# A change to a kernel

A Trainium2 kernel in raw Bass. Each change is traced through the code before it is run; then its result is given, and at the end why.

## The inputs

From the reference program:

~~~python
kernel_name = 'mk_xattn_ffn_d2_seqx_r8_34bc14'
~~~

The reference program's inputs, by name, type and shape:

~~~text
x: float32 [1, 1024, 128]
ctx_1024: float32 [1, 6404, 128]
mask_BxS2_ik0: int32 [1, 6404]
L0_xattn_Wq: float32 [128, 128]
L0_xattn_bq: float32 [128]
L0_xattn_Wk: float32 [128, 128]
L0_xattn_bk: float32 [128]
L0_xattn_Wv: float32 [128, 128]
L0_xattn_bv: float32 [128]
L0_ffn_norm_scale: float32 [128]
L0_ffn_wg: float32 [128, 16]
L0_ffn_bg: float32 [16]
L0_ffn_w1: float32 [16, 128, 256]
L0_ffn_b1: float32 [16, 256]
L0_ffn_w2: float32 [16, 128, 128]
L0_ffn_b2: float32 [16, 128]
L1_xattn_ln_l_w: float32 [128]
L1_xattn_ln_l_b: float32 [128]
L1_xattn_ln_c_w: float32 [128]
L1_xattn_ln_c_b: float32 [128]
L1_xattn_Wq: float32 [128, 1024]
L1_xattn_Wkv: float32 [128, 2048]
L1_xattn_Wo: float32 [1024, 128]
L1_xattn_bo: float32 [128]
L1_ffn_Wg: float32 [128, 8]
L1_ffn_We: float32 [8, 128, 128]
~~~

## The kernel

This version passes the check below. Parts that the changes do not touch are left out, as marked.

~~~python
import math
from contextlib import ExitStack
import concourse.bass as bass
from concourse import mybir
F32 = mybir.dt.float32
F16 = mybir.dt.float16
BF16 = mybir.dt.bfloat16
I32 = mybir.dt.int32
ALU = mybir.AluOpType
ACT = mybir.ActivationFunctionType
AX = mybir.AxisListType
P = 128
SQ = 1024
QT = SQ // P
SK = 6404
KT = -(-SK // P)
KC = -(-SK // 512)
KT4 = 4 * KC
KPAD = KT4 * P
LAST = SK - (KT - 1) * P
D = 128
H = 16
W0 = 8
QUADS = H // 4
D1 = 64
VW = 2 * D1 + 1
# ... lines 27 to 29 left out
E0 = 16
TOP0 = 4
E1 = 8
TOP1 = 2
EPS = 1e-5
LIMIT = 7.0
ALPHA = 1.702
MASKED = -10000.0
NO_KEY = -30000.0
CLIP = 11.0
SA = 16.0
SW = 256.0
SCORE = SA * SA
MASK_ROW = 24
MAX_ROW = 25
EXP_HI = math.exp(CLIP + SHIFT1)
EXP_LO = math.exp(-CLIP + SHIFT1)
WINDOW = 4
SPREAD = -MASKED - 200.0
ENTRY_SPREAD = 0.98 * SPREAD / 2 * SCORE / W0
C_ID = 0
C_ROWSEL = C_ID + P
C_NLOW_K = C_ROWSEL + 4
C_NLOW_Q = C_NLOW_K + 1
C_ADD_K = C_NLOW_Q + 1
C_ADD_Q = C_ADD_K + 1
C_MASKROW = C_ADD_Q + 1
C_TRI = C_MASKROW
C_LN = C_TRI + E0 * E0
C_VROW = C_LN + 4
C_N = C_VROW + 1
EW = 3 * P + 2
EWBUF = 4
COPIED = 3
ARENA = 39984
W1_AT = 18240
PROJ = 3 * KC + 2
AHEAD = 3
def build(nc, x, ctx, ctx_t, mask, consts, mask_sel, w0, b0, bv0, norm_scale, wg0, bg0, ew0, b2,
          ln1, w1, wo, bo, wg1, we1, out):
    with ExitStack() as stack:
        def sb(name, shape, dt):
            return stack.enter_context(nc.sbuf_tensor(name, shape, dt))
        def psum(name, shape, dt):
            return stack.enter_context(nc.psum_tensor(name, shape, dt))
        def sem(name):
            return stack.enter_context(nc.semaphore(name))
# ... lines 77 to 80 left out
        xres = sb("xres", [P, QT, D], F32)
# ... lines 82 to 85 left out
            def __init__(self, of, at=0):
                self.of, self.at = of, at
            def take(self, n, dt=F32):
                words = n if dt in (F32, I32) else -(-n // 2)
                v = self.of[:, self.at:self.at + words]
                self.at += words
                return v if dt == F32 else v.bitcast(dt)
# ... lines 93 to 135 left out
        ewb = r.take(EWBUF * EW).rearrange("p (b n) -> p b n", b=EWBUF)
        fab = r.take(7 * SQ)
        fa, fb, fsig = ([fab[:, (2 * i + j) * SQ:(2 * i + j + 1) * SQ] for j in range(2)] for i in range(3))
        fs = fab[:, 6 * SQ:7 * SQ]
        xn = r.take(QT * D).rearrange("p (t d) -> p t d", d=D)
        gT = r.take(SQ)[0:E0, :]
        b2s = r.take(D)[0:E0, :]
# ... lines 143 to 155 left out
        xT1 = r.take(SQ)
# ... lines 157 to 196 left out
        gate = r.take(QT * E0).rearrange("p (t e) -> p t e", e=E0)
        lg = r.take(QT * E0).rearrange("p (t e) -> p t e", e=E0)
        rank = r.take(QT * E0).rearrange("p (t e) -> p t e", e=E0)
# ... lines 200 to 205 left out
        gate1 = r.take(QT * E1).rearrange("p (t e) -> p t e", e=E1)
# ... lines 207 to 215 left out
        ident = cst[:, C_ID:C_ID + P]
        def rowsel(j):
            return cst[:, C_ROWSEL + j:C_ROWSEL + j + 1]
        S = psum("S", [P, 2, SQ], F32)
        A = psum("A", [P, 4, 512], F32)
        S4 = S[:, :, :].rearrange("p b (c n) -> p (b c) n", n=512)
        T4 = A[:, :, :]
        M4 = [S4[:, 0:2, :], S4[:, 2:4, :], T4[:, 0:2, :], T4[:, 2:4, :]]
# ... lines 224 to 236 left out
        dve_step = sem("dve_step")
# ... lines 238 to 291 left out
        gmax_done = sem("gmax_done")
        gexp_done = sem("gexp_done")
        gates_ready = sem("gates_ready")
        gateT_ready = sem("gateT_ready")
        gateT_copied = sem("gateT_copied")
        b2_ready = sem("b2_ready")
        ffn_base = sem("ffn_base")
        h_ready = sem("h_ready")
        a_raw = sem("a_raw")
        a_ready = sem("a_ready")
        b_ready = sem("b_ready")
        h_read = sem("h_read")
        sig_ready = sem("sig_ready")
        glu_done = sem("glu_done")
        s_ready = sem("s_ready")
        y_ready = sem("y_ready")
        y_added = sem("y_added")
# ... lines 309 to 312 left out
        ex1_ready = sem("ex1_ready")
        ex1_added = sem("ex1_added")
        out_ready = sem("out_ready")
        attn0_done = sem("attn0_done")
        PIECE = KPAD // 4
        block = stack.enter_context(nc.Block())
        @block.sync
        def _(sp):
            sp.dma_start(cst[:, :], consts).then_inc(ld_cst, 16)
            sp.dma_start(xres[:, :, :], x.rearrange("(t p) d -> p t d", p=P)).then_inc(ld_x, 16)
            full = (KT - 1) * P
            sp.dma_start(c_raw[:, 0:KT - 1, :], ctx[0:full, :].rearrange("(t p) d -> p t d", p=P)).then_inc(ld_ctx, 16)
# ... lines 325 to 329 left out
            for b in range(EWBUF):
                sp.dma_start(ewb[:, b, :], ew0[b, :, :]).then_inc(ld_ew[b], 16)
            sp.dma_start(w1f, w1).then_inc(ld_w1, 16)
            sp.dma_start(ln1s, ln1).then_inc(ld_w1, 16)
            with sp.Fori(0, E0 // EWBUF - 1) as i:
                for b in range(EWBUF):
                    sp.wait_ge(y_ready, EWBUF * i + b + 1)
                    sp.dma_start(ewb[:, b, :], ew0[EWBUF * i + EWBUF + b, :, :]).then_inc(ld_ew[b], 16)
            sp.wait_ge(w1_split, 1)
            for dst, src in ((wos, wo), (we1s, we1), (bo1, bo), (wg1s, wg1)):
                sp.dma_start(dst, src).then_inc(ld_end, 16)
            sp.wait_ge(out_ready, 1)
            sp.dma_start(out.rearrange("(t p) d -> p t d", p=P), xres[:, :, :]).then_inc(stored, 16)
            sp.wait_ge(stored, 16)
        @block.gpsimd
        def _(pool):
            steps = [0]
            def step(ins):
                steps[0] += 1
                ins.then_inc(pool_step, 1)
                pool.wait_ge(pool_step, steps[0])
            nc.gpsimd.memset(c_raw[:, KT - 1:KT4, :], 0.0).then_inc(raw_zeroed, 1)
            pool.sem_inc(cn_done, 2)
            def cn_low(c, b):
                n = bass.ds(512 * c, 512)
                pool.wait_ge(yf_ready, c + 3)
                pool.wait_ge(cn_done, c + 2)
                nc.gpsimd.tensor_tensor(cn_lo[:, n], yf[:, b, :], cn_hi[:, n], ALU.subtract).then_inc(cn_done, 1)
# ... lines 358 to 367 left out
            def low(n, o, f, h):
                pool.wait_ge(proj_done, n + 3)
                pool.wait_ge(proj_read, n + 2)
                nc.gpsimd.tensor_tensor(o, f, h, ALU.subtract).then_inc(proj_done, 1)
# ... lines 372 to 427 left out
        def act_sqrt(act, n, std, var):
            act.wait_ge(var_ready, n)
            nc.scalar.activation(std, var, ACT.Sqrt).then_inc(std_ready, 1)
        @block.scalar
        def _(act):
# ... lines 433 to 436 left out
            act.wait_ge(hatT_ready, 1)
            nc.scalar.activation(xT_hi, S[:, 0, :], ACT.Copy, scale=SA).then_inc(hatT_copied, 1)
            act.wait_ge(ld_ctx_t, 16)
            for i in range(4):
                nc.scalar.activation(cT_hi[:, i * PIECE:(i + 1) * PIECE], cT[:, i * PIECE:(i + 1) * PIECE],
                                     ACT.Copy, scale=SA).then_inc(cT_hi_ready, 1)
            act_sqrt(act, 2, cstd, cvar)
            act.sem_inc(yf_ready, 2)
            def scaled(c, b):
                act.wait_ge(tr_done, c + 3)
                act.wait_ge(cn_done, c + 1)
                nc.scalar.activation(cn_hi[:, bass.ds(512 * c, 512)], S4[:, b, :], ACT.Identity, bias=ln1c[:, 3:4],
                                     scale=ln1c[:, 2:3])
                nc.scalar.activation(yf[:, b, :], S4[:, b, :], ACT.Identity, bias=ln1c[:, 3:4],
                                     scale=ln1c[:, 2:3]).then_inc(yf_ready, 1)
            with act.Fori(0, KC // 2) as i:
                for b in range(2):
                    scaled(2 * i + b, b)
            scaled(KC - 1, 0)
            for g in range(QUADS):
# ... lines 457 to 459 left out
                nc.scalar.activation(probs[:, g % 2, :], S[:, g % 2, :], ACT.Identity, bias=qkcol[:, g:g + 1],
                                     scale=SA / (SA * SW * math.sqrt(W0))).then_inc(q0_f, 1)
            act.sem_inc(k0_f, 4)
            act.sem_inc(exp_done[0], 2)
            def attention0(C0, NC):
                with act.Fori(0, NC) as c:
                    for g in range(QUADS):
                        act.wait_ge(k0_psum, 4 * c + g + 1)
                        act.wait_ge(k0_done, 4 * c + g + 1)
                        nc.scalar.activation(kf[:, g, :], S4[:, g, :], ACT.Identity, bias=qkcol[:, QUADS + g:QUADS + g + 1],
                                             scale=1.0 / SW).then_inc(k0_f, 1)
                    for u in range(4):
                        act.wait_ge(v0_psum, 4 * c + u + 1)
                        nc.scalar.activation(v0[:, 4 * (C0 + c) + u, :, W0:2 * W0],
                                             T4[:, u, 0:D].rearrange("p (h w) -> p h w", w=W0),
                                             ACT.Copy, scale=1.0 / SW).then_inc(v0_hi, 1)
                nc.scalar.preload_act_table(ACT.Exp)
                act.sem_inc(mx_copied, COPIED)
                def copied(h, c, k, dst):
                    act.wait_ge(mx_psum, (h * NC + c) * 4 + k + 1)
                    nc.scalar.activation(dst[:, k, :], M4[k].rearrange("p m n -> p (m n)"), ACT.Copy,
                                         scale=1.0 / SCORE).then_inc(mx_copied, 1)
                with act.Fori(0, H // 2) as pair:
                    for a in range(2):
# ... lines 484 to 492 left out
                def exps0(h, c):
                    for u in range(4):
                        g = 4 * (h * NC + c) + u
                        act.wait_ge(scores_ready[0], g + 1)
                        act.wait_ge(pv_done[0], g + 1)
                        nc.scalar.activation(probs0[u], S[:, u % 2, :], ACT.Exp, scale=1.0 / SCORE)\
                            .then_inc(exp_done[0], 1)
                def copy_sums0(h, a):
                    act.wait_ge(pv_done[0], (h + 1) * (4 * NC) + 4)
                    nc.scalar.copy(sums0[:, bass.ds(QT * VW0 * h, QT * VW0)], T4[:, a, 0:QT * VW0])\
                        .then_inc(sums0_copied, 1)
                def head0(h, a, last_head=False):
                    with act.Fori(1, NC) as c:
                        exps0(h, c)
                    if not last_head:
                        exps0(h + 1, 0)
                    copy_sums0(h, a)
                exps0(0, 0)
                with act.Fori(0, H // 2 - 1) as pair:
                    for a in range(2):
                        head0(2 * pair + a, a)
                head0(H - 2, 0)
                head0(H - 1, 1, last_head=True)
            act.wait_ge(q0_done, QUADS)
            act.wait_ge(window_ready, 1)
            with act.If(act.value_load(window[0:1, :], min_val=0, max_val=1) > 0):
                attention0(KC - WINDOW, WINDOW)
            with act.Else():
                attention0(0, KC)
            act_sqrt(act, 3, xstd, xvar)
            act_sqrt(act, 4, xstd, xvar)
            act.wait_ge(hatT_ready, 2)
            nc.scalar.copy(fT, S[:, 0, :]).then_inc(hatT_copied, 1)
            act.wait_ge(gmax_done, 1)
            nc.scalar.activation(gate[:, :, :], lg[:, :, :], ACT.Exp).then_inc(gexp_done, 1)
            act.wait_ge(gateT_ready, 1)
            nc.scalar.copy(gT, S[0:E0, 0, :]).then_inc(gateT_copied, 1)
            nc.scalar.preload_act_table(ACT.Sigmoid)
            with act.Fori(0, E0 // EWBUF) as i:
                for b in range(EWBUF):
                    e = EWBUF * i + b
                    act.wait_ge(h_ready, e + 1)
                    act.wait_ge(glu_done, e + 1)
                    nc.scalar.activation(fa[b % 2], S[:, 0, :], ACT.Identity, bias=ewb[:, b, 3 * P:3 * P + 1])\
                        .then_inc(a_raw, 1)
                    act.wait_ge(s_ready, e + 1)
                    nc.scalar.activation(fb[b % 2], S[:, 1, :], ACT.Identity, bias=ewb[:, b, 3 * P + 1:3 * P + 2])\
                        .then_inc(h_read, 1)
                    act.wait_ge(a_ready, e + 1)
                    nc.scalar.activation(fsig[b % 2], fa[b % 2], ACT.Sigmoid, scale=ALPHA).then_inc(sig_ready, 1)
            act_sqrt(act, 5, xstd, xvar)
            act_sqrt(act, 6, xstd, xvar)
            act.wait_ge(hatT_ready, 3)
            nc.scalar.activation(probs[:, 0, :], S[:, 0, :], ACT.Identity, bias=ln1c[:, 1:2],
                                 scale=ln1c[:, 0:1]).then_inc(latf_ready, 1)
            nc.scalar.preload_act_table(ACT.Exp)
            def evacuate(n, out_hi, scale, width, at):
                act.wait_ge(proj_psum, n + 1)
                src = T4[:, 3, 0:width]
                f = proj_f.rearrange("p b n -> p (b n)")[:, at:at + width]
                nc.scalar.activation(out_hi, src if len(out_hi.shape) == 2 else src.rearrange(
                    "p (t w) -> p t w", w=D1), ACT.Copy, scale=scale).then_inc(proj_hi, 1)
                nc.scalar.activation(f, src, ACT.Copy, scale=scale).then_inc(proj_read, 1)
            def k1_slot(n, c, half, b):
                act.wait_ge(proj_done, n + 3 - half)
                evacuate(n, k1[:, b, bass.ds(512 * c + 256 * half, 256)], 1.0 / SW, 256, 256 * half)
            def v1_slot(n, c, b, last):
                act.wait_ge(proj_done, n + 1)
# ... lines 561 to 564 left out
                o = v1[b]
                nc.scalar.activation(o[:, 4 * c:4 * c + 2, D1:2 * D1], T4[:, 3, 0:2 * D1].rearrange(
                    "p (t w) -> p t w", w=D1), ACT.Copy, scale=1.0 / SW)
                nc.scalar.activation(o[0:LAST, 4 * c + 2, D1:2 * D1], T4[0:LAST, 3, 2 * D1:3 * D1], ACT.Copy,
                                     scale=1.0 / SW).then_inc(proj_hi, 1)
                nc.scalar.activation(proj_f[:, 2, 0:3 * D1], T4[:, 3, 0:3 * D1], ACT.Copy,
                                     scale=1.0 / SW).then_inc(proj_read, 1)
            def q1_slot(n, half, b):
                act.wait_ge(proj_done, n + 3)
                evacuate(n, q1_hi[:, b, half * 512:half * 512 + 512], 1.0 / SW, 512, 0)
            def slots1(h, b, c, u, first=None, last=False):
                n = h * PROJ + 3 * c + (2 if first is None else first)
                if u < 2:
                    k1_slot(n + u, c, u, b)
                elif u == 2:
                    v1_slot(n + 2, c, b, last)
                elif first is not None:
                    q1_slot(n + 3, first, b)
            def exp1(g, u):
                act.wait_ge(scores_ready[1], g + 1)
                act.wait_ge(pv_done[1], g + 1)
                nc.scalar.activation(probs1[u % 4], S[:, u % 2, :], ACT.Exp, bias=shift1,
                                     scale=1.0 / (SCORE * math.sqrt(D1))).then_inc(exp_done[1], 1)
            def copy_sums(h):
                act.wait_ge(pv_done[1], (h + 1) * KT4 + 4)
                act.wait_ge(head_done, h + 1)
                for k in range(3):
                    q = slice(3 * k, min(3 * k + 3, QT))
                    w = (q.stop - q.start) * VW
                    last = nc.scalar.copy(acc_f[:, q, :], T4[:, k, 0:w].rearrange("p (q w) -> p q w", w=VW))
                last.then_inc(acc_copied, 1)
            def head1(h, hb, first_head=False, last_head=False):
                def chunk(c, first=None, last=False):
                    for u in range(4):
                        if first == 0 and u == 0 and not first_head:
                            copy_sums(h - 1)
                        if not last_head:
                            slots1(h + 1, 1 - hb, c, u, first, last)
                        if not (last and last_head and u >= 4 - AHEAD):
                            exp1(h * KT4 + 4 * c + u + AHEAD, u + AHEAD)
# ... lines 605 to 649 left out
            for c in range(8):
                act.wait_ge(oT_ready, c + 1)
                nc.scalar.copy(oT[:, c, :], S[:, c % 2, :]).then_inc(oT_copied, 1)
            act_sqrt(act, 7, xstd, xvar)
            act.wait_ge(hatT_ready, 4)
            nc.scalar.copy(xT1, S[:, 0, :]).then_inc(hatT_copied, 1)
            act.wait_ge(gmax_done, 2)
            nc.scalar.activation(gate1[:, :, :], lg1[:, :, :], ACT.Exp).then_inc(gexp_done, 1)
        @block.tensor
        def _(pe):
            def transposes(n, src, dst):
                pe.wait_ge(hat_ready, n)
                for t in range(QT):
                    last = nc.tensor.transpose(dst[:, t * P:(t + 1) * P], src[:, t, :], ident)
                last.then_inc(hatT_ready, 1)
            def split_product(o, l_hi, l_lo, r_hi, r_lo, **kw):
                nc.tensor.matmul(o, l_hi, r_hi, start=True, stop=False, **kw)
                nc.tensor.matmul(o, l_lo, r_hi, start=False, stop=False, **kw)
                return nc.tensor.matmul(o, l_hi, r_lo, start=False, stop=True, **kw)
# ... lines 669 to 672 left out
            def ctx_transposes(c, b):
                pe.wait_ge(xb_ready, c + 1)
                pe.wait_ge(yf_ready, c + 1)
                for u in range(4):
                    last = nc.tensor.transpose(S4[:, b, u * P:(u + 1) * P], xb[:, b, u * P:(u + 1) * P], ident)
                last.then_inc(tr_done, 1)
# ... lines 679 to 694 left out
            def hi(p, q):
                return p[:, q * P:(q + 1) * P].bitcast(BF16)[:, 1::2]
# ... lines 697 to 700 left out
            def attention0(C0, NC):
# ... lines 702 to 739 left out
                def scores0(g, u, quad, h, t):
                    pe.wait_ge(exp_done[0], g + 1)
                    for half in range(2):
                        last = nc.tensor.matmul(S[:, u % 2, half * 512:half * 512 + 512], ks[:, quad, bass.ds(P * t, P)],
                                                qz[:, h, half * 512:half * 512 + 512], start=True, stop=True)
                    last.then_inc(scores_ready[0], 1)
                def pv0(g, u, h, t, a):
                    pe.wait_ge(low_ready[0], g + 1)
                    for q in range(QT):
                        o = T4[:, a, q * VW0:(q + 1) * VW0]
                        nc.tensor.matmul(o, hi(probs0[u], q), v0[:, t, h, 0:VW0], start=False, stop=False,
                                         skip_group_check=True)
                        last = nc.tensor.matmul(o[:, W0:VW0], plow0[u % 2][:, q * P:(q + 1) * P], v0[:, t, h, W0:VW0],
                                                start=False, stop=False, skip_group_check=True)
                    last.then_inc(pv_done[0], 1)
                pe.sem_inc(pv_done[0], 4)
                pe.wait_ge(maxT_read, 8)
                pe.wait_ge(v0_ones, 1)
                for u in range(AHEAD):
                    scores0(u, u, 0, 0, 4 * C0 + u)
                def quad0(quad, last_quad):
                    for j in range(4):
                        h = quad * 4 + j
                        def chunk(c, last):
                            for u in range(4):
                                g = 4 * (h * NC + c) + u
                                t = 4 * (C0 + c) + u
                                if not last or u < 4 - AHEAD:
                                    scores0(g + AHEAD, u + AHEAD, quad, h, t + AHEAD)
                                elif j < 3 or not last_quad:
                                    scores0(g + AHEAD, u + AHEAD, quad + (j == 3), h + 1, 4 * C0 + u + AHEAD - 4)
                                if not last and u == 0:
                                    pe.wait_ge(acc_zero, h + 1)
                                pv0(g, u, h, t, j % 2)
                        with pe.Fori(0, NC - 1) as c:
                            chunk(c, False)
                        chunk(NC - 1, True)
                with pe.Fori(0, QUADS - 1) as quad:
                    quad0(quad, False)
                quad0(QUADS - 1, True)
            pe.wait_ge(window_ready, 1)
            with pe.If(pe.value_load(window[0:1, :], min_val=0, max_val=1) > 0):
                attention0(KC - WINDOW, WINDOW)
            with pe.Else():
                attention0(0, KC)
            transposes(2, xn, S[:, 0, :])
            pe.wait_ge(ld_ffn0, 64)
            pe.wait_ge(hatT_copied, 3)
            for t in range(QT):
                last = nc.tensor.matmul(T4[:, 2, t * E0:(t + 1) * E0], fT[:, t * P:(t + 1) * P], wg0s,
                                        start=True, stop=True)
            last.then_inc(logits_ready, 1)
            pe.wait_ge(gates_ready, 1)
            for t in range(QT):
                last = nc.tensor.transpose(S[0:E0, 0, t * P:(t + 1) * P], gate[:, t, :], ident)
            last.then_inc(gateT_ready, 1)
            pe.wait_ge(gateT_copied, 1)
            for t in range(QT):
                last = nc.tensor.matmul(T4[:, t // 4, (t % 4) * P:(t % 4 + 1) * P], gT[:, t * P:(t + 1) * P], b2s,
                                        start=True, stop=True)
            last.then_inc(b2_ready, 1)
            def expert_h(e, b, i):
                pe.wait_ge(ld_ew[b], 16 * i + 16)
                pe.wait_ge(h_read, e + 1)
                for ab in range(2):
                    for half in range(2):
                        n = slice(half * 512, half * 512 + 512)
                        last = nc.tensor.matmul(S[:, ab, n], ewb[:, b, ab * P:(ab + 1) * P], fT[:, n],
                                                start=True, stop=True)
                last.then_inc(h_ready, 1)
            def expert_y(e, b):
                pe.wait_ge(s_ready, e + 3)
                pe.wait_ge(y_added, e + 1)
                for t in range(QT):
                    last = nc.tensor.matmul(T4[:, t // 4, (t % 4) * P:(t % 4 + 1) * P], fs[:, t * P:(t + 1) * P],
                                            ewb[:, b, 2 * P:3 * P], start=True, stop=True)
                last.then_inc(y_ready, 1)
            expert_h(0, 0, 0)
            with pe.Fori(0, E0 // EWBUF - 1) as i:
                for b in range(EWBUF):
                    e = EWBUF * i + b
                    expert_h(e + 1, (b + 1) % EWBUF, i + (b + 1) // EWBUF)
                    expert_y(e, b)
            for b in range(EWBUF):
                e = E0 - EWBUF + b
                if b < EWBUF - 1:
                    expert_h(e + 1, b + 1, E0 // EWBUF - 1)
                expert_y(e, b)
            transposes(3, xn, S[:, 0, :])
            pe.wait_ge(w1_split, 1)
            pe.wait_ge(hatT_copied, 5)
            pe.wait_ge(v1_const, 1)
            def free_bank(n, u, early):
                if not early:
                    pe.wait_ge(proj_read, n + 1)
                elif isinstance(n, int) and n < 3:
                    pe.wait_ge(proj_read, 1)
                else:
                    pe.wait_ge(proj_done, n + 1)
                return T4[:, 3 - u if early else 3, :]
            def k1_slot(h, n, c, half, early):
                bank = free_bank(n, half, early)
                k = bass.ds(512 * c + 256 * half, 256)
                split_product(bank[:, 0:256], wk1_hi[:, h, :], wk1_lo[:, h, :], cn_hi[:, k], cn_lo[:, k])\
                    .then_inc(proj_psum, 1)
            def v1_slot(h, n, c, last, early):
                bank = free_bank(n, 2, early)
                for u in range(3 if last else 4):
                    t = bass.ds(512 * c + P * u, P)
                    o = bank[:, u * D1:(u + 1) * D1]
                    nc.tensor.matmul(o, cn_hi[:, t], wv1_hi[:, h, :], start=(u == 0), stop=False, skip_group_check=True)
                    nc.tensor.matmul(o, cn_hi[:, t], wv1_lo[:, h, :], start=False, stop=False, skip_group_check=True)
                    end = nc.tensor.matmul(o, cn_lo[:, t], wv1_hi[:, h, :], start=False, stop=True,
                                           skip_group_check=True)
                end.then_inc(proj_psum, 1)
            def q1_slot(h, n, half, early):
                bank = free_bank(n, 3, early)
                k = slice(half * 512, half * 512 + 512)
                split_product(bank, wq1_hi[:, h, :], wq1_lo[:, h, :], lat_hi[:, k], lat_lo[:, k])\
                    .then_inc(proj_psum, 1)
            def slots1(h, c, u, first=None, last=False, early=False):
                n = h * PROJ + 3 * c + (2 if first is None else first)
                if u < 2:
                    k1_slot(h, n + u, c, u, early)
                elif u == 2:
                    v1_slot(h, n + 2, c, last, early)
                elif first is not None:
                    q1_slot(h, n + 3, first, early)
            def scores1(g, u, hb, t):
                pe.wait_ge(exp_done[1], g + 1)
                for half in range(2):
                    n = slice(half * 512, half * 512 + 512)
                    k = k1[:, hb, bass.ds(P * t, P)]
                    nc.tensor.matmul(S[:, u % 2, n], k, q1_hi[:, hb, n], start=True, stop=False)
                    last = nc.tensor.matmul(S[:, u % 2, n], k, q1_lo[:, hb, n], start=False, stop=True)
                last.then_inc(scores_ready[1], 1)
            def pv1(g, u, hb, t, first):
                pe.wait_ge(low_ready[1], g + 1)
                for q in range(QT):
                    at = (q % 3) * VW
                    o = T4[:, q // 3, at:at + VW]
                    nc.tensor.matmul(o, hi(probs1[u], q), v1[hb][:, t, 0:VW], start=(first and q % 3 == 0),
                                     stop=False, skip_group_check=True)
                    last = nc.tensor.matmul(o[:, D1:VW], plow1[u % 2][:, q * P:(q + 1) * P], v1[hb][:, t, D1:VW],
                                            start=False, stop=False, skip_group_check=True)
                last.then_inc(pv_done[1], 1)
            def head1(h, hb, first_head=False, last_head=False):
# ... lines 887 to 905 left out
                chunk(KC - 1, last=True)
            pe.sem_inc(pv_done[1], 4)
            for c in range(2):
                for u in range(4):
# ... lines 910 to 926 left out
            for c in range(8):
                if c >= 2:
                    pe.wait_ge(oT_copied, c - 1)
                for t in range(QT):
                    last = nc.tensor.transpose(S[:, c % 2, t * P:(t + 1) * P], o1[:, t, c * P:(c + 1) * P], ident)
                last.then_inc(oT_ready, 1)
            pe.wait_ge(ld_end, 64)
            pe.wait_ge(oT_copied, 8)
            for t in range(QT):
                for c in range(8):
                    last = nc.tensor.matmul(T4[:, t // 4, (t % 4) * P:(t % 4 + 1) * P], oT[:, c, t * P:(t + 1) * P],
                                            wos[:, c, :], start=(c == 0), stop=(c == 7))
            last.then_inc(proj_ready, 1)
            transposes(4, xhat, S[:, 0, :])
            pe.wait_ge(hatT_copied, 6)
            for t in range(QT):
                last = nc.tensor.matmul(T4[:, 2, t * E1:(t + 1) * E1], xT1[:, t * P:(t + 1) * P], wg1s,
                                        start=True, stop=True)
            last.then_inc(logits_ready, 1)
            for t in range(QT):
                if t >= 2:
                    pe.wait_ge(ex1_added, t - 1)
                for half in range(2):
                    last = nc.tensor.matmul(S[:, t % 2, half * 512:half * 512 + 512], xT1[:, t * P:(t + 1) * P],
                                            we1s[:, half * 512:half * 512 + 512], start=True, stop=True)
                last.then_inc(ex1_ready, 1)
        @block.vector
        def _(dve):
            steps = [0]
            norms = [0]
            def step(ins):
                steps[0] += 1
                ins.then_inc(dve_step, 1)
                dve.wait_ge(dve_step, steps[0])
            def finish_stats(st, tmp, mean, var):
                step(nc.vector.tensor_tensor(mean, st[:, :, 1], st[:, :, 4], ALU.add))
                step(nc.vector.tensor_tensor(tmp, st[:, :, 1], st[:, :, 4], ALU.subtract))
                step(nc.vector.tensor_scalar(mean, mean, 0.5, None, ALU.mult))
                step(nc.vector.tensor_scalar(tmp, tmp, 0.5, None, ALU.mult))
                step(nc.vector.tensor_tensor(tmp, tmp, tmp, ALU.mult))
                step(nc.vector.tensor_tensor(var, st[:, :, 2], st[:, :, 5], ALU.add))
                step(nc.vector.tensor_scalar(var, var, 1.0 / D, EPS, ALU.mult, ALU.add))
                return nc.vector.tensor_tensor(var, var, tmp, ALU.add)
            def row_stats(src):
                for t in range(QT):
                    last = nc.vector.bn_stats(bst[:, t, :], src[:, t, :])
                step(last)
            def rsqrt_var(ins, std, out_rstd):
                norms[0] += 1
                ins.then_inc(var_ready, 1)
                dve.wait_ge(std_ready, norms[0])
                step(nc.vector.reciprocal(out_rstd, std))
            def layer_norm(src, dst, ready=None):
                row_stats(src)
                rsqrt_var(finish_stats(bst, stat[:, 0:QT], xmean, xvar), xstd, xrstd)
                for t in range(QT):
                    last = nc.vector.tensor_scalar(dst[:, t, :], src[:, t, :], xmean[:, t:t + 1], xrstd[:, t:t + 1],
                                                   ALU.subtract, ALU.mult)
                if ready:
                    last.then_inc(ready, 1)
                else:
                    step(last)
            dve.wait_ge(ld_x, 16)
            layer_norm(xres, xhat, hat_ready)
            dve.wait_ge(ld_w0, 16)
            step(nc.vector.tensor_reduce(wmax, w0f[:, 512:1024], AX.X, ALU.max, apply_absolute_value=True))
# ... lines 993 to 1017 left out
            def normalized(c, b):
                dve.wait_ge(tr_done, c + 1)
                for u in range(4):
                    t = 4 * c + u
                    last = nc.vector.tensor_scalar(xb[:, b, u * P:(u + 1) * P], c_raw[:, t, :], cmean[:, bass.ds(t, 1)],
                                                   crstd[:, bass.ds(t, 1)], ALU.subtract, ALU.mult)
                last.then_inc(xb_ready, 1)
# ... lines 1025 to 1063 left out
            def attention0(C0, NC):
# ... lines 1065 to 1090 left out
                def direct(h, c):
                    dve.wait_ge(mx_psum, (h * NC + c) * 4 + COPIED + 1)
                    nc.vector.tensor_reduce(mp[:, c, h, :], M4[COPIED], AX.X, ALU.max).then_inc(mx_read, 1)
                with dve.Fori(0, H // 2) as pair:
                    for a in range(2):
# ... lines 1096 to 1130 left out
                for a in range(2):
                    nc.vector.memset(T4[:, a, 0:QT * VW0], 0.0).then_inc(acc_zero, 1)
                def low0(g, u):
                    dve.wait_ge(exp_done[0], g + 3)
                    dve.wait_ge(pv_done[0], g + 3)
                    nc.vector.tensor_tensor(plow0[u % 2], probs0[u], probs0[u].bitcast(BF16)[:, 1::2], ALU.subtract)\
                        .then_inc(low_ready[0], 1)
                def lows0(h, c):
                    for u in range(4):
                        low0(4 * (h * NC + c) + u, u)
                def head0(h, a, first_head=False, last_head=False):
                    lows0(h, 1)
                    if not first_head:
                        dve.wait_ge(sums0_copied, h)
                        nc.vector.memset(T4[:, 1 - a, 0:QT * VW0], 0.0).then_inc(acc_zero, 1)
                    with dve.Fori(2, NC) as c:
                        lows0(h, c)
                    if not last_head:
                        lows0(h + 1, 0)
# ... lines 1150 to 1157 left out
            dve.wait_ge(window_ready, 1)
            counted = steps[0]
            with dve.If(dve.value_load(window[0:1, :], min_val=0, max_val=1) > 0):
                attention0(KC - WINDOW, WINDOW)
            steps[0] = counted
            with dve.Else():
                attention0(0, KC)
# ... lines 1165 to 1171 left out
            step(nc.vector.tensor_tensor(o0, o0, rec0.unsqueeze(3).to_broadcast([P, H, QT, W0]), ALU.mult))
            step(nc.vector.tensor_tensor(xres[:, :, :], xres[:, :, :], h0[:, :, :], ALU.add))
            nc.vector.tensor_tensor(xres[:, :, :], xres[:, :, :], bvs.unsqueeze(1).to_broadcast([P, QT, D]), ALU.add)\
                .then_inc(attn0_done, 1)
            dve.wait_ge(attn0_done, 1)
            layer_norm(xres, xhat)
            row_stats(xhat)
            step(finish_stats(bst, stat[:, 0:QT], xmean, xvar))
# ... lines 1180 to 1185 left out
            last.then_inc(hat_ready, 1)
            step(nc.vector.tensor_tensor(xres[:, :, :], xres[:, :, :], xhat[:, :, :], ALU.add))
            def ranks(src, n, rk, buf, k):
                gt = buf[:, 0:QT * n * n].rearrange("p (t e f) -> p t e f", e=n, f=n)
                eq = buf[:, QT * n * n:2 * QT * n * n].rearrange("p (t e f) -> p t e f", e=n, f=n)
                tri = cst[:, C_TRI:C_TRI + E0 * E0].rearrange("p (e f) -> p e f", e=E0)[:, 0:n, 0:n]
                for t in range(QT):
                    of = src[:, t, :].unsqueeze(1).to_broadcast([P, n, n])
                    to = src[:, t, :].unsqueeze(2).to_broadcast([P, n, n])
                    nc.vector.tensor_tensor(gt[:, t, :, :], of, to, ALU.is_gt)
                    last = nc.vector.tensor_tensor(eq[:, t, :, :], of, to, ALU.is_equal)
                step(last)
                for t in range(QT):
                    last = nc.vector.tensor_tensor(eq[:, t, :, :], eq[:, t, :, :], tri, ALU.mult)
                step(last)
                step(nc.vector.tensor_tensor(gt, gt, eq, ALU.add))
                step(nc.vector.tensor_reduce(rk, gt, AX.X, ALU.add))
                step(nc.vector.tensor_scalar(rk, rk, k - 0.5, None, ALU.is_lt))
            dve.wait_ge(logits_ready, 1)
            step(nc.vector.tensor_tensor(lg[:, :, :], T4[:, 2, 0:QT * E0].rearrange("p (t e) -> p t e", e=E0),
                                         bg0s.unsqueeze(1).to_broadcast([P, QT, E0]), ALU.add))
            ranks(lg, E0, rank, fab, TOP0)
            step(nc.vector.tensor_reduce(gmax, lg[:, :, :], AX.X, ALU.max))
            nc.vector.tensor_tensor(lg[:, :, :], lg[:, :, :], gmax.unsqueeze(2).to_broadcast([P, QT, E0]),
                                    ALU.subtract).then_inc(gmax_done, 1)
            dve.wait_ge(gexp_done, 1)
            step(nc.vector.tensor_tensor(gate[:, :, :], gate[:, :, :], rank[:, :, :], ALU.mult))
            step(nc.vector.tensor_reduce(gsum, gate[:, :, :], AX.X, ALU.add))
            step(nc.vector.reciprocal(grec, gsum))
            nc.vector.tensor_tensor(gate[:, :, :], gate[:, :, :], grec.unsqueeze(2).to_broadcast([P, QT, E0]),
                                    ALU.mult).then_inc(gates_ready, 1)
            y8 = T4[:, 0:2, :].rearrange("p b (t d) -> p (b t) d", d=D)
            dve.wait_ge(b2_ready, 1)
            step(nc.vector.tensor_tensor(xres[:, :, :], xres[:, :, :], y8, ALU.add))
            dve.sem_inc(h_read, 1)
            dve.sem_inc(y_added, 1)
            dve.sem_inc(s_ready, 2)
            dve.sem_inc(glu_done, 2)
            def expert_clips(e, b):
                dve.wait_ge(a_raw, e + 1)
                nc.vector.tensor_scalar(fa[b], fa[b], LIMIT, None, ALU.min).then_inc(a_ready, 1)
                dve.wait_ge(h_read, e + 2)
                nc.vector.tensor_scalar(fb[b], fb[b], LIMIT, -LIMIT, ALU.min, ALU.max).then_inc(b_ready, 1)
            def expert_s(e, b):
                dve.wait_ge(sig_ready, e + 1)
                nc.vector.tensor_tensor(fsig[b], fsig[b], fa[b], ALU.mult).then_inc(glu_done, 1)
                dve.wait_ge(glu_done, e + 3)
                dve.wait_ge(b_ready, e + 1)
                nc.vector.scalar_tensor_tensor(out=fs, in0=fb[b], scalar=1.0, in1=fsig[b], op0=ALU.add, op1=ALU.mult)\
                    .then_inc(s_ready, 1)
            def expert_add(e):
                dve.wait_ge(y_ready, e + 1)
                for t in range(QT):
                    last = nc.vector.scalar_tensor_tensor(out=xres[:, t, :], in0=y8[:, t, :],
                                                          scalar=gate[:, t, bass.ds(e, 1)], in1=xres[:, t, :],
                                                          op0=ALU.mult, op1=ALU.add)
                last.then_inc(y_added, 1)
            expert_clips(0, 0)
            expert_s(0, 0)
            expert_clips(1, 1)
            expert_add(0)
            expert_s(1, 1)
            with dve.Fori(1, E0 // 2) as i:
                for b in range(2):
                    e = 2 * i + b
                    expert_clips(e, b)
                    expert_add(e - 1)
                    expert_s(e, b)
            expert_add(E0 - 1)
            dve.wait_ge(y_added, E0 + 1)
            layer_norm(xres, xhat)
            layer_norm(xhat, xn, hat_ready)
            dve.wait_ge(hat_ready, 3)
            dve.wait_ge(hatT_ready, 3)
            nc.vector.memset(v1[0][:, KT - 1:KT4, :], 0.0)
            step(nc.vector.memset(v1[1][:, KT - 1:KT4, :], 0.0))
            nc.vector.memset(shift1, SHIFT1)
# ... lines 1263 to 1268 left out
            nc.vector.tensor_tensor(lat_lo, probs[:, 0, :], lat_hi, ALU.subtract).then_inc(hatT_copied, 2)
            dve.sem_inc(proj_read, 1)
            dve.sem_inc(proj_done, 3)
            dve.sem_inc(head_done, 1)
            def clip(g, u):
                dve.wait_ge(exp_done[1], g + 3)
                nc.vector.tensor_scalar(probs1[u % 4], probs1[u % 4], EXP_HI, EXP_LO, ALU.min, ALU.max)\
                    .then_inc(clipped, 1)
            def low1(g, u):
                dve.wait_ge(clipped, g + 1)
                dve.wait_ge(pv_done[1], g + 3)
                nc.vector.tensor_tensor(plow1[u % 2], probs1[u], probs1[u].bitcast(BF16)[:, 1::2], ALU.subtract)\
                    .then_inc(low_ready[1], 1)
            def head1(h, first_head=False, last_head=False):
                def chunk(c, last=False):
                    for u in range(4):
                        g = h * KT4 + 4 * c + u
                        if not (last and last_head and u == 3):
                            clip(g + 1, u + 1)
                        low1(g, u)
# ... lines 1289 to 1294 left out
            def reciprocals(h):
                dve.wait_ge(acc_copied, h + 1)
                nc.vector.tensor_scalar(rec, acc_f[:, :, 2 * D1], SA, None, ALU.mult).then_inc(acc_rec, 1)
                dve.wait_ge(acc_rec, 2 * h + 1)
                nc.vector.reciprocal(rec, rec).then_inc(acc_rec, 1)
            def early1(c, u, first=None, last=False):
# ... lines 1301 to 1306 left out
                if u < 2:
                    end = nc.vector.scalar_tensor_tensor(out=k, in0=src[D1:P, 0:256], scalar=1.0 / SW, in1=k,
                                                         op0=ALU.mult, op1=ALU.subtract)
                elif u == 2:
                    w = (2 if last else 4) * D1
                    end = nc.vector.scalar_tensor_tensor(out=v[:, :, 0:D1], in0=src[:, 0:w].rearrange("p (t w) -> p t w", w=D1), scalar=1.0 / SW, in1=v[:, :, D1:2 * D1],
                                                         op0=ALU.mult, op1=ALU.subtract)
                    if last:
                        v = v1[0][0:LAST, 4 * c + 2, :]
                        end = nc.vector.scalar_tensor_tensor(out=v[:, 0:D1], in0=src[0:LAST, w:w + D1], scalar=1.0 / SW, in1=v[:, D1:2 * D1],
                                                         op0=ALU.mult, op1=ALU.subtract)
                else:
                    q = slice(first * 512, first * 512 + 512)
                    end = nc.vector.scalar_tensor_tensor(out=q1_lo[:, 0, q], in0=src, scalar=1.0 / SW, in1=q1_hi[:, 0, q],
# ... lines 1321 to 1330 left out
            dve.wait_ge(proj_done, PROJ + 3)
            dve.sem_inc(proj_read, PROJ)
            clip(0, 0)
            head1(0, first_head=True)
# ... lines 1335 to 1339 left out
            dve.wait_ge(ld_end, 64)
            step(nc.vector.tensor_tensor(xres[:, :, :], xres[:, :, :], y8, ALU.add))
            step(nc.vector.tensor_tensor(xres[:, :, :], xres[:, :, :], bo1.unsqueeze(1).to_broadcast([P, QT, D]),
                                         ALU.add))
            layer_norm(xres, xhat, hat_ready)
            dve.wait_ge(logits_ready, 2)
            step(nc.vector.tensor_copy(lg1[:, :, :], T4[:, 2, 0:QT * E1].rearrange("p (t e) -> p t e", e=E1)))
            step(nc.vector.tensor_reduce(gmax, lg1[:, :, :], AX.X, ALU.max))
            nc.vector.tensor_tensor(lg1[:, :, :], lg1[:, :, :], gmax.unsqueeze(2).to_broadcast([P, QT, E1]),
                                    ALU.subtract).then_inc(gmax_done, 1)
            dve.wait_ge(gexp_done, 2)
            for passes in range(2):
                step(nc.vector.tensor_reduce(gsum, gate1[:, :, :], AX.X, ALU.add))
                if passes == 1:
                    step(nc.vector.tensor_scalar(gsum, gsum, 1e-9, None, ALU.add))
                step(nc.vector.reciprocal(grec, gsum))
                step(nc.vector.tensor_tensor(gate1[:, :, :], gate1[:, :, :],
                                             grec.unsqueeze(2).to_broadcast([P, QT, E1]), ALU.mult))
                if passes == 0:
                    ranks(gate1, E1, rank1, probs[:, 0, :], TOP1)
                    step(nc.vector.tensor_tensor(gate1[:, :, :], gate1[:, :, :], rank1[:, :, :], ALU.mult))
            for t in range(QT):
                dve.wait_ge(ex1_ready, t + 1)
                for e in range(E1):
                    last = nc.vector.scalar_tensor_tensor(
                        out=xres[:, t, :], in0=S[:, t % 2, e * P:(e + 1) * P], scalar=gate1[:, t, e:e + 1],
                        in1=xres[:, t, :], op0=ALU.mult, op1=ALU.add)
                    if e < E1 - 1:
                        step(last)
                last.then_inc(ex1_added, 1)
            dve.wait_ge(ex1_added, QT)
            nc.vector.memset(rec, 0.0).then_inc(out_ready, 1)
def kernel(**inputs):
    import numpy as np
    import concourse.bacc as bacc
    from concourse.bass_utils import run_bass_kernel_spmd
    a = {k: np.asarray(v) for k, v in inputs.items()}
    f32 = np.float32
    def rows0(w):
        t = np.zeros((D, H, 4, W0), f32)
        t[:, :, 0:3, :] = w.T.reshape(D, H, 1, W0)
        return t.reshape(D, H * 32)
    def col0(b):
        t = np.zeros((H, 4, W0), f32)
        t[:, 0:3, :] = b.reshape(H, 1, W0)
        return t.reshape(QUADS, P).T
    def twice(w):
        t = np.zeros((D, H, 2, D1), f32)
        t[...] = w.reshape(D, H, 1, D1)
        return t.reshape(D, H * 2 * D1)
    def bcast(v):
        return np.broadcast_to(v, (P, v.shape[-1]))
# ... lines 1392 to 1399 left out
    cst[:, C_ADD_Q] = np.where(row == MASK_ROW, SCORE, 0.0)
    cst[:, C_TRI:C_TRI + E0 * E0] = np.tril(np.ones((E0, E0)), -1).reshape(1, -1)
    for n, name in enumerate(("L1_xattn_ln_l_w", "L1_xattn_ln_l_b", "L1_xattn_ln_c_w", "L1_xattn_ln_c_b")):
        cst[:, C_LN + n] = a[name]
# ... lines 1404 to 1415 left out
    arrays = {
        "x": a["x"].reshape(SQ, D),
        "ctx": ctx,
        "ctx_t": ctx_t,
# ... lines 1420 to 1440 left out
    args = {k: nc.dram_tensor(f"in_{k}", v.shape, mybir.dt.from_np(v.dtype), kind="ExternalInput").ap()
            for k, v in arrays.items()}
    out = nc.dram_tensor("out_x", (SQ, D), F32, kind="ExternalOutput").ap()
# ... lines 1444 to 1447 left out
~~~

## The check

Each version is built for the chip and then run in the instruction-level simulator with its race detector on. The run must end, and the outputs must be finite and agree with the reference within bounds. A version can fail by a data race, a semaphore race, a deadlock, NaN or inf, wrong values, a read of memory that it has not written, or a refusal by the build. The simulator fills memory that was never written with NaN and refuses most reads of bytes that still belong to an earlier tile.

## Change 1, to the kernel above

~~~diff
--- before.py
+++ after.py
@@ -523,23 +523,31 @@
             act_sqrt(act, 4, xstd, xvar)
             act.wait_ge(hatT_ready, 2)
             nc.scalar.copy(fT, S[:, 0, :]).then_inc(hatT_copied, 1)
+            def expert_ab(e, b):
+                act.wait_ge(h_ready, e + 1)
+                act.wait_ge(glu_done, e + 1)
+                nc.scalar.activation(fa[b % 2], S[:, 0, :], ACT.Identity, bias=ewb[:, b, 3 * P:3 * P + 1])\
+                    .then_inc(a_raw, 1)
+                act.wait_ge(s_ready, e + 1)
+                nc.scalar.activation(fb[b % 2], S[:, 1, :], ACT.Identity, bias=ewb[:, b, 3 * P + 1:3 * P + 2])\
+                    .then_inc(h_read, 1)
+            def expert_sig(e, b):
+                act.wait_ge(a_ready, e + 1)
+                nc.scalar.activation(fsig[b % 2], fa[b % 2], ACT.Sigmoid, scale=ALPHA).then_inc(sig_ready, 1)
+            expert_ab(0, 0)
             act.wait_ge(gmax_done, 1)
             nc.scalar.activation(gate[:, :, :], lg[:, :, :], ACT.Exp).then_inc(gexp_done, 1)
             act.wait_ge(gateT_ready, 1)
-            nc.scalar.copy(gT, S[0:E0, 0, :]).then_inc(gateT_copied, 1)
+            nc.scalar.copy(gT, T4[0:E0, 2:4, :].rearrange("p b n -> p (b n)")).then_inc(gateT_copied, 1)
             nc.scalar.preload_act_table(ACT.Sigmoid)
-            with act.Fori(0, E0 // EWBUF) as i:
+            expert_sig(0, 0)
+            for b in range(1, EWBUF):
+                expert_ab(b, b)
+                expert_sig(b, b)
+            with act.Fori(1, E0 // EWBUF) as i:
                 for b in range(EWBUF):
-                    e = EWBUF * i + b
-                    act.wait_ge(h_ready, e + 1)
-                    act.wait_ge(glu_done, e + 1)
-                    nc.scalar.activation(fa[b % 2], S[:, 0, :], ACT.Identity, bias=ewb[:, b, 3 * P:3 * P + 1])\
-                        .then_inc(a_raw, 1)
-                    act.wait_ge(s_ready, e + 1)
-                    nc.scalar.activation(fb[b % 2], S[:, 1, :], ACT.Identity, bias=ewb[:, b, 3 * P + 1:3 * P + 2])\
-                        .then_inc(h_read, 1)
-                    act.wait_ge(a_ready, e + 1)
-                    nc.scalar.activation(fsig[b % 2], fa[b % 2], ACT.Sigmoid, scale=ALPHA).then_inc(sig_ready, 1)
+                    expert_ab(EWBUF * i + b, b)
+                    expert_sig(EWBUF * i + b, b)
             act_sqrt(act, 5, xstd, xvar)
             act_sqrt(act, 6, xstd, xvar)
             act.wait_ge(hatT_ready, 3)
@@ -789,15 +797,6 @@
                 last = nc.tensor.matmul(T4[:, 2, t * E0:(t + 1) * E0], fT[:, t * P:(t + 1) * P], wg0s,
                                         start=True, stop=True)
             last.then_inc(logits_ready, 1)
-            pe.wait_ge(gates_ready, 1)
-            for t in range(QT):
-                last = nc.tensor.transpose(S[0:E0, 0, t * P:(t + 1) * P], gate[:, t, :], ident)
-            last.then_inc(gateT_ready, 1)
-            pe.wait_ge(gateT_copied, 1)
-            for t in range(QT):
-                last = nc.tensor.matmul(T4[:, t // 4, (t % 4) * P:(t % 4 + 1) * P], gT[:, t * P:(t + 1) * P], b2s,
-                                        start=True, stop=True)
-            last.then_inc(b2_ready, 1)
             def expert_h(e, b, i):
                 pe.wait_ge(ld_ew[b], 16 * i + 16)
                 pe.wait_ge(h_read, e + 1)
@@ -815,6 +814,15 @@
                                             ewb[:, b, 2 * P:3 * P], start=True, stop=True)
                 last.then_inc(y_ready, 1)
             expert_h(0, 0, 0)
+            pe.wait_ge(gates_ready, 1)
+            for t in range(QT):
+                last = nc.tensor.transpose(T4[0:E0, 2 + t // 4, (t % 4) * P:(t % 4 + 1) * P], gate[:, t, :], ident)
+            last.then_inc(gateT_ready, 1)
+            pe.wait_ge(gateT_copied, 1)
+            for t in range(QT):
+                last = nc.tensor.matmul(T4[:, t // 4, (t % 4) * P:(t % 4 + 1) * P], gT[:, t * P:(t + 1) * P], b2s,
+                                        start=True, stop=True)
+            last.then_inc(b2_ready, 1)
             with pe.Fori(0, E0 // EWBUF - 1) as i:
                 for b in range(EWBUF):
                     e = EWBUF * i + b
@@ -944,10 +952,12 @@
                                         start=True, stop=True)
             last.then_inc(logits_ready, 1)
             for t in range(QT):
-                if t >= 2:
-                    pe.wait_ge(ex1_added, t - 1)
+                if t >= 4:
+                    pe.wait_ge(ex1_added, t - 3)
+                elif t == 3:
+                    pe.wait_ge(gmax_done, 2)
                 for half in range(2):
-                    last = nc.tensor.matmul(S[:, t % 2, half * 512:half * 512 + 512], xT1[:, t * P:(t + 1) * P],
+                    last = nc.tensor.matmul(M4[t % 4][:, half, :], xT1[:, t * P:(t + 1) * P],
                                             we1s[:, half * 512:half * 512 + 512], start=True, stop=True)
                 last.then_inc(ex1_ready, 1)
         @block.vector
@@ -1201,10 +1211,13 @@
                 step(nc.vector.tensor_tensor(gt, gt, eq, ALU.add))
                 step(nc.vector.tensor_reduce(rk, gt, AX.X, ALU.add))
                 step(nc.vector.tensor_scalar(rk, rk, k - 0.5, None, ALU.is_lt))
+            dve.sem_inc(h_read, 1)
+            dve.sem_inc(s_ready, 2)
+            dve.sem_inc(glu_done, 2)
             dve.wait_ge(logits_ready, 1)
             step(nc.vector.tensor_tensor(lg[:, :, :], T4[:, 2, 0:QT * E0].rearrange("p (t e) -> p t e", e=E0),
                                          bg0s.unsqueeze(1).to_broadcast([P, QT, E0]), ALU.add))
-            ranks(lg, E0, rank, fab, TOP0)
+            ranks(lg, E0, rank, fab[:, 3 * SQ:7 * SQ], TOP0)
             step(nc.vector.tensor_reduce(gmax, lg[:, :, :], AX.X, ALU.max))
             nc.vector.tensor_tensor(lg[:, :, :], lg[:, :, :], gmax.unsqueeze(2).to_broadcast([P, QT, E0]),
                                     ALU.subtract).then_inc(gmax_done, 1)
@@ -1215,12 +1228,6 @@
             nc.vector.tensor_tensor(gate[:, :, :], gate[:, :, :], grec.unsqueeze(2).to_broadcast([P, QT, E0]),
                                     ALU.mult).then_inc(gates_ready, 1)
             y8 = T4[:, 0:2, :].rearrange("p b (t d) -> p (b t) d", d=D)
-            dve.wait_ge(b2_ready, 1)
-            step(nc.vector.tensor_tensor(xres[:, :, :], xres[:, :, :], y8, ALU.add))
-            dve.sem_inc(h_read, 1)
-            dve.sem_inc(y_added, 1)
-            dve.sem_inc(s_ready, 2)
-            dve.sem_inc(glu_done, 2)
             def expert_clips(e, b):
                 dve.wait_ge(a_raw, e + 1)
                 nc.vector.tensor_scalar(fa[b], fa[b], LIMIT, None, ALU.min).then_inc(a_ready, 1)
@@ -1241,6 +1248,9 @@
                                                           op0=ALU.mult, op1=ALU.add)
                 last.then_inc(y_added, 1)
             expert_clips(0, 0)
+            dve.wait_ge(b2_ready, 1)
+            step(nc.vector.tensor_tensor(xres[:, :, :], xres[:, :, :], y8, ALU.add))
+            dve.sem_inc(y_added, 1)
             expert_s(0, 0)
             expert_clips(1, 1)
             expert_add(0)
@@ -1358,15 +1368,20 @@
                 if passes == 0:
                     ranks(gate1, E1, rank1, probs[:, 0, :], TOP1)
                     step(nc.vector.tensor_tensor(gate1[:, :, :], gate1[:, :, :], rank1[:, :, :], ALU.mult))
-            for t in range(QT):
-                dve.wait_ge(ex1_ready, t + 1)
+            for t2 in range(0, QT, 2):
+                dve.wait_ge(ex1_ready, t2 + 2)
                 for e in range(E1):
-                    last = nc.vector.scalar_tensor_tensor(
-                        out=xres[:, t, :], in0=S[:, t % 2, e * P:(e + 1) * P], scalar=gate1[:, t, e:e + 1],
-                        in1=xres[:, t, :], op0=ALU.mult, op1=ALU.add)
-                    if e < E1 - 1:
-                        step(last)
-                last.then_inc(ex1_added, 1)
+                    for t in (t2, t2 + 1):
+                        if e:
+                            dve.wait_ge(dve_step, steps[0] - 1)
+                        last = nc.vector.scalar_tensor_tensor(
+                            out=xres[:, t, :], in0=M4[t % 4][:, e // 4, (e % 4) * P:(e % 4 + 1) * P],
+                            scalar=gate1[:, t, e:e + 1], in1=xres[:, t, :], op0=ALU.mult, op1=ALU.add)
+                        if e < E1 - 1:
+                            last.then_inc(dve_step, 1)
+                            steps[0] += 1
+                        else:
+                            last.then_inc(ex1_added, 1)
             dve.wait_ge(ex1_added, QT)
             nc.vector.memset(rec, 0.0).then_inc(out_ready, 1)
 def kernel(**inputs):
~~~

### Trace

**Step 1. The hunks in order.**
- ACT, router phase: `expert_ab` and `expert_sig` are split out. `expert_ab(0, 0)` moves before the gate Exp. `gT` is now copied from `T4[0:E0, 2:4, :]`. Experts 1 to 3 are peeled and the Fori starts at 1.
- PE, router phase: the gate transposes and b2 products move after `expert_h(0, 0, 0)`. The transposes write T4 banks 2 and 3 instead of S.
- PE, tail: experts rotate over four bank pairs `M4[t % 4]`. The waits are `ex1_added >= t - 3` for t >= 4 and `gmax_done >= 2` at t == 3.
- DVE, before the logits: `h_read` +1, `s_ready` +2 and `glu_done` +2 move up. `ranks` scratch becomes `fab[:, 3*SQ:7*SQ]`.
- DVE: the b2 add and `y_added` +1 move after `expert_clips(0, 0)`.
- DVE, tail: two tokens tiles are interleaved per expert, with `dve.wait_ge(dve_step, steps[0] - 1)` replacing a full step.

**Step 2. Does early `expert_ab(0, 0)` hit the scratch of `ranks`?** `fa[0]` is words 0 to 1023 of `fab`, and `fb[0]` is `2*SQ` to `3*SQ`. In `ranks`, `gt` takes 8·256 = 2048 words and `eq` takes 2048, so together 4·SQ from 3·SQ to 7·SQ, exactly the end of `fab`. They cover `fb[1]`, `fsig` and `fs`. ACT writes `fsig[0]` only after `a_ready >= 1`, issued by `expert_clips(0, 0)` after every stepped op of `ranks`. `fb[1]` is written later still. Disjoint or ordered.

**Step 3. Earlier owners of the arena words under `fa[0]`.** Part of that layout is left out. ACT's write follows `h_ready >= 1`. That follows PE's `h_read >= 1`, which DVE raises after `step(... xres, xhat, ALU.add)`. It therefore has behind it the PE history that stood before the old first write in `ranks`, and the DVE history up to that stepped `xres` add. No new exposure appears in the printed lines.

**Step 4. Can the moved start cause a deadlock?** PE: `hatT_copied >= 3`, logits, then `expert_h(0, 0, 0)` needs `ld_ew[0] >= 16` and `h_read >= 1`, both available. ACT then needs `h_ready` 1, `glu_done` 1 (value 2) and `s_ready` 1 (value 2), and raises `h_read` to 2. `gmax_done`, `gexp_done`, `gates_ready`, `gateT_ready`, `gateT_copied` and `b2_ready` follow in a line. DVE's `expert_clips(0, 0)` needs `a_raw` 1 and `h_read` 2, both already raised by ACT. ACT's `expert_sig(0, 0)` then receives `a_ready` 1. Expert 1 needs `h_ready` 2, which PE gives in its Fori after `h_read >= 2`. The middle Fori and the last trip (experts 12 to 15) keep the old counts. The chain ends.

**Step 5. Is a semaphore wait met by a mixed increment?** `h_read` is raised by DVE and ACT. PE's first wait is for 1, and ACT's first increment depends on `h_ready`, which comes after that wait. `s_ready` and `glu_done` are raised by DVE only. `y_added` 1 is raised after the stepped y8 add, and PE's first `expert_y` waits for it. Each value has one source.

**Step 6. Banks in the router phase.** The expert 0 products use all of S. The fT copy is closed by `hatT_copied >= 3`, and the exps before it on S are closed through `low_ready`. The gate transposes write T4 banks 2 and 3. The logits in bank 2 were read by a stepped DVE op before `gates_ready`. ACT reads banks 2 and 3 after `gateT_ready`, while the b2 products use banks 0 and 1 after `gateT_copied`. The new source view is 16 by 1024 FP32 over two adjacent banks, the same size per partition as `S[0:E0, 0, :]`. ACT may read PSUM and write SBUF. No collision.

**Step 7. Tail banks.** t = 0 and 1 use S, freed by `hatT_copied >= 6` and `oT_copied >= 8`. t = 2 uses T4 banks 0 and 1, whose y8 was read by a stepped op before `hat_ready` 4. t = 3 uses T4 banks 2 and 3; `gmax_done >= 2` comes after the stepped `tensor_copy` of the logits. t = 4 waits `ex1_added >= 1`, t = 5 waits 2, and t = 7 waits 4. DVE raises them in order t2, t2+1. While PE refills S banks 0 and 1 for t = 4, DVE may still read S bank 3 for t = 1, which is another bank. DVE waits `ex1_ready` 2, 4, 6, 8; for 6, PE needs only `ex1_added` 2, already given. This closes without a cycle.

**Step 8. Does `steps[0] - 1` always cover the accumulator's last write?** Let S0 be the count on entering a pair.
- e = 0: t2 makes S0+1, t2+1 makes S0+2; no wait.
- e = 1, t2: `steps[0]` is S0+2, the wait is S0+1, t2's e = 0. Right. t2+1: `steps[0]` is S0+3, the wait is S0+2. Right.
- e = 6 (a middle pattern to its end): t2 makes S0+13, t2+1 makes S0+14.
- e = 7, t2: the wait is S0+13, t2's e = 6. Right. This op takes the `else` branch, `last.then_inc(ex1_added, 1)`, and `steps[0]` stays S0+14.
- e = 7, t2+1: the wait is again S0+13. The needed write is (e = 6, t2+1), which raises S0+14.

So the last op of every odd tile reads and writes `xres[:, t, :]` without a wait covering the previous write to the same bytes.

**Step 9. Does something else close it?** Between them stands only (e = 7, t2), which waits S0+13 and signals `ex1_added`, on which DVE waits only at the very end. `ex1_ready` is waited once per pair, before e = 0. The Trainium skill's VectorE page says the pipeline drain does not make a same-engine read-after-write safe, and that a semaphore is what orders it. It also reports that one intervening DVE op removed the stale reads as measured, so silicon values may well be right here. That is an observation about timing, though, and no semaphore carries this dependency. The old code had `step(last)` there. The fault recurs for t = 1, 3, 5 and 7, on every schedule.

**Step 10. Weighing.** The router half appears closed, its riskiest write being `fa[0]`, held off by the 3·SQ offset. The tail's count is short by one at e = 7 of the odd tile. With a race detector running, the forecast is a data race on `xres` between consecutive accumulations on the Vector engine. The chance of passing rests on the detector accepting one intervening op as an order.

Verdict before the run: it fails with a data race (chance of passing: 8 in 100).

### Result

The version failed with a data race.

~~~text
RaceCondition: Single-core race (core 0)
READ(xres) without proper synchronization with prior op WRITE(xres) which is DVE instruction #2964, but this READ is only synchronized with DVE instructions through #2963.
Prior Instruction I-16450 : DVE TensorScalarPtr wait:S[dve_step]>=141 out=[dt.float32@xres_set+128:[[1024, 128], [1, 128]]] in=[dt.float32@S_set+1792:[[2048, 128], [1, 128]], dt.float32@small_set+1051:[[1792, 128], [1, 1]], dt.float32@xres_set+128:[[1024, 128], [1, 128]]] op0=AluOpType.mult reverse0=False op1=AluOpType.add reverse1=False apply_transpose=False is_tensor_scalar_addr=False is_scalar_tensor_tensor=True is_tensor_tensor_scan=False negate_second_output=False  update:S[dve_step]++1
Current Instruction I-16454 : DVE TensorScalarPtr wait:S[dve_step]>=142 out=[dt.float32@xres_set+128:[[1024, 128], [1, 128]]] in=[dt.float32@S_set+1920:[[2048, 128], [1, 128]], dt.float32@small_set+1052:[[1792, 128], [1, 1]], dt.float32@xres_set+128:[[1024, 128], [1, 128]]] op0=AluOpType.mult reverse0=False op1=AluOpType.add reverse1=False apply_transpose=False is_tensor_scalar_addr=False is_scalar_tensor_tensor=True is_tensor_tensor_scan=False negate_second_output=False  update:S[ex1_added]++1
~~~

## Trying a fix

Step 8 found this fault. The `xres_set+128` accesses are t = 1: prior I-16450 (e = 6, #2964) waits 141 and raises 143. Current I-16454 (e = 7) waits 142, reaching #2963. Only this last odd-tile wait needs the full count `steps[0]`.

~~~diff
--- before.py
+++ after.py
@@ -1374,5 +1374,5 @@
                     for t in (t2, t2 + 1):
                         if e:
-                            dve.wait_ge(dve_step, steps[0] - 1)
+                            dve.wait_ge(dve_step, steps[0] - 1 if e < E1 - 1 or t == t2 else steps[0])
                         last = nc.vector.scalar_tensor_tensor(
                             out=xres[:, t, :], in0=M4[t % 4][:, e // 4, (e % 4) * P:(e % 4 + 1) * P],
~~~

With S0 the count on entering a pair, the odd tile at e = 7 now waits for S0+14, the value its e = 6 write raises. That increment is already issued, so no deadlock follows. Every other wait keeps its correct count, and the pairs stay interleaved. The remaining risk is a fault that this one hid: bank reuse from t = 4 onward or the final `ex1_added` wait. Both counts recount correctly, so a pass is likely. Chance of passing: 93 in 100.

The patched version passed the check.

The pass confirms that the e = 7 wait of every odd tile now covers its e = 6 write, and that no fault hidden behind the first showed in the simulator; the patched version was not run on a chip. The patch cures the fault: one wait rises by one count, to the write that its op reads. The two tiles stay interleaved and no part of the change is given up. The router and bank hunks passed only together with the tail.

## Why change 1 failed

The rule that decides comes from the message: a read on the Vector engine of bytes that the same engine wrote needs a wait that covers that write, or an explicit drain, even with another op in between. Before the change, `step(last)` after each of e = 0 to 6 gave that wait. The skill's VectorE page agrees that the pipeline drain is no fence, but reports that one intervening DVE op removed the measured stale reads, so harm on a chip is unsettled.

The trace in hindsight. The forecast was right. Step 8 decided it, and step 9 rightly found no other wait between the two writes. Step 1 misnames one thing: in PE's tail it is the token tiles `t`, not the experts, that rotate over the four bank pairs `M4[t % 4]`; step 7 counts them rightly. The result settles the doubt of step 10: the checker does not accept one intervening op as an order. The patched version's pass supports the simulator side of steps 2 to 7, since its router and bank changes are the same. Step 3 rested partly on arena lines left out.

To carry over. When interleaved accumulation chains share one step counter and wait for a fixed distance back, recount the last round if its ops signal a different semaphore, because the counter stops there and the waits of the later chains in that round fall short of their own last writes, here by one.
